# A change to a kernel

A Trainium2 kernel in raw Bass. Each change is traced through the code before it is run; then its result is given, and at the end why.

## The inputs

From the reference program:

~~~python
kernel_name = 'mk_early_fusion_d4_tok_img768_r4_f5456f'
~~~

The reference program's inputs, by name, type and shape:

~~~text
x: float32 [16, 1, 256, 256]
txt: float32 [16, 128, 192]
L0_tok_w: float32 [192, 1024]
L0_tok_b: float32 [192]
L0_attn_Wq: float32 [192, 192]
L0_attn_Wk: float32 [192, 192]
L0_attn_Wv: float32 [192, 192]
L0_ffn_router_w: float32 [8, 192]
L0_ffn_Wg: float32 [8, 768, 192]
L0_ffn_Wu: float32 [8, 768, 192]
L0_ffn_Wd: float32 [8, 192, 768]
L1_attn_Wqkv: float32 [576, 192]
L1_attn_Wproj: float32 [192, 192]
L1_attn_bproj: float32 [192]
L1_attn_s_q: float32 []
L1_attn_s_k: float32 []
L1_attn_s_v: float32 []
L1_attn_s_attn: float32 []
L1_attn_s_after: float32 []
L1_ffn_Wr: float32 [16, 192]
L1_ffn_W1: float32 [16, 192, 768]
L1_ffn_b1: float32 [16, 768]
L1_ffn_W2: float32 [16, 768, 192]
L1_ffn_b2: float32 [16, 192]
L2_attn_W_qkv: float32 [192, 576]
L2_attn_W_proj: float32 [192, 192]
L2_attn_b_proj: float32 [192]
L2_attn_gamma: float32 [192]
L2_attn_beta: float32 [192]
L2_attn_random_features: float32 [64, 16]
L2_ffn_weights_in: float32 [21, 192]
L2_ffn_weights_out: float32 [21, 192]
L3_attn_w_qkv: float32 [576, 192]
L3_attn_w_proj: float32 [192, 192]
L3_attn_b_proj: float32 [192]
L3_ffn_phi: float32 [64, 16, 192]
L3_ffn_ln_g: float32 [64, 192]
L3_ffn_ln_b: float32 [64, 192]
L3_ffn_w1: float32 [64, 192, 384]
L3_ffn_b1: float32 [64, 384]
L3_ffn_w2: float32 [64, 384, 192]
L3_ffn_b2: float32 [64, 192]
~~~

## The kernel

This version passes the check below. Parts that the changes do not touch are left out, as marked.

~~~python
from contextlib import ExitStack
import numpy as np
import concourse.bass as bass
from concourse import mybir
F32 = mybir.dt.float32
BF16 = mybir.dt.bfloat16
I32 = mybir.dt.int32
U32 = mybir.dt.uint32
ALU = mybir.AluOpType
ACT = mybir.ActivationFunctionType
AXX = mybir.AxisListType.X
B, N, D = 16, 192, 192
H2 = 96
TILES = 2 * B
T = B * N
LANES = 2
TURNS = B // LANES
# ... lines 18 to 21 left out
def ds(start, size):
    return bass.ds(start, size)
class Core:
    def __init__(self, nc, ctx):
        self.nc, self.ctx, self.sems = nc, ctx, []
# ... lines 27 to 31 left out
    def sb(self, name, shape, dt=F32, ctx=None):
        return (ctx or self.ctx).enter_context(self.nc.sbuf_tensor(name, shape, dt))
    def ps(self, name, shape, ctx, dt=F32):
# ... lines 35 to 46 left out
def embed(k, patchesT, tok_wT, tok_b, txt, visits):
# ... lines 48 to 50 left out
    with ExitStack() as ctx:
# ... lines 52 to 55 left out
        ones = k.sb("tok_ones", [1, 128], ctx=ctx)
# ... lines 57 to 59 left out
        turns = B // 2 // LANES
# ... lines 61 to 81 left out
        def _(pool):
# ... lines 83 to 87 left out
            nc.gpsimd.memset(ones[:], 1.0).then_inc(consts, 1)
            nc.gpsimd.memset(zeros[:], 0.0).then_inc(consts, 1)
        @block.tensor
        def _(pe):
            pe.wait_ge(w_in, 32)
            pe.wait_ge(consts, 3)
            with pe.Fori(0, turns) as i:
                for u in range(LANES):
                    pe.wait_ge(pat_in[u], i * 16 + 16)
                    pe.wait_ge(stored, i * LANES + u + 1)
                    pe.matmul(acc[u][:, 0:D], ones[:], bias[:], start=True, stop=False)
# ... lines 99 to 111 left out
def norm_stats(k, name, src=None):
    nc = k.nc
    x = k.h if src is None else src
    with ExitStack() as ctx:
        stats = k.sb(f"{name}_stats", [H2, TILES, 6], ctx=ctx)
        both, apart, squares, spread, within, var, std, warm = (
            k.sb(f"{name}_{x}", [H2, TILES], ctx=ctx) for x in ("both", "apart", "squares", "spread", "within", "var", "std", "warm"))
# ... lines 119 to 121 left out
        def _(dve):
            nc.vector.memset(warm[:], 1.0).then_inc(warmed, 1)
# ... lines 124 to 131 left out
            nc.vector.tensor_scalar(k.mean[:], both[:], 0.5, None, ALU.mult)
            nc.vector.scalar_tensor_tensor(out=spread[:], in0=apart[:], scalar=0.25, in1=apart[:],
                                           op0=ALU.mult, op1=ALU.mult)
            nc.vector.tensor_scalar(within[:], squares[:], 1.0 / D, EPS, ALU.mult, ALU.add).then_inc(stepped, 1)
            dve.wait_ge(stepped, 3)
            nc.vector.tensor_tensor(var[:], spread[:], within[:], ALU.add).then_inc(varied, 1)
# ... lines 138 to 140 left out
        def _(act):
            act.wait_ge(warmed, 1)
            nc.scalar.activation(std[:], warm[:], ACT.Sqrt).then_inc(warmed, 1)
            act.wait_ge(warmed, 2)
            act.wait_ge(varied, 1)
            nc.scalar.activation(std[:], var[:], ACT.Sqrt).then_inc(rooted, 1)
def normed_rows(k, out, i, u):
    for t in range(2):
        at = ds((i * LANES + u) * 2 + t, 1)
        last = k.nc.vector.tensor_scalar(out[:, t:t + 1, :], k.h[:, at, :], k.mean[:, at], k.rstd[:, at],
                                         ALU.subtract, ALU.mult)
# ... lines 152 to 160 left out
def attention0(k, WqT, WkT, WvT):
    nc, h = k.nc, k.h
    with ExitStack() as ctx:
# ... lines 164 to 169 left out
        bank = [[k.ps(f"a0_bank{u}{j}", [128, 512], ctx) for j in range(4)] for u in range(LANES)]
        S = {x: k.sem(f"a0_{x}") for x in (
            "w_in", "rows", "turned", "xT", "qkv", "qT", "kT", "v", "scores", "nmax", "prob", "probs_turned",
            "probT", "out", "den", "rden", "added")}
# ... lines 174 to 219 left out
        def _(act):
            with act.Fori(0, TURNS) as i:
# ... lines 222 to 228 left out
                for u in range(LANES):
                    act.wait_ge(S["nmax"], i * LANES + u + 1)
                    for t in range(2):
                        last = nc.scalar.activation(prob[u][:, t, :], view(u, 0)[:, t, :], ACT.Exp,
# ... lines 233 to 235 left out
        def _(dve):
            with dve.Fori(0, TURNS) as i:
# ... lines 238 to 245 left out
                for u in range(LANES):
                    dve.wait_ge(S["probs_turned"], i * LANES + u + 1)
                    nc.vector.tensor_copy(probT[u][:], view(u, 1)).then_inc(S["probT"], 1)
                    nc.vector.tensor_scalar(den[u][:], psum_[u][:], float(D) ** 0.5, None, ALU.mult).then_inc(S["den"], 1)
                    dve.wait_ge(S["den"], i * LANES + u + 1)
                    nc.vector.reciprocal(rden[u][:], den[u][:]).then_inc(S["rden"], 1)
                for u in range(LANES):
# ... lines 253 to 255 left out
                    for t in range(2):
                        nc.vector.scalar_tensor_tensor(out=h[:, ds(t0 + t, 1), :], in0=view(u, 2)[:, t:t + 1, :],
                                                       scalar=rden[u][:, t:t + 1], in1=h[:, ds(t0 + t, 1), :],
                                                       op0=ALU.mult, op1=ALU.add)
# ... lines 260 to 319 left out
def route(k, name, logits, gate, wts, place_of, expert_of, E, probs_first):
    nc = k.nc
    NT = tiles_of(E)
    MOST = T // ROWS
    with ExitStack() as ctx:
# ... lines 325 to 328 left out
        iota_i, tri, ones = small("iota_i", NT, I32), small("tri", H2), small("ones", H2)
# ... lines 330 to 341 left out
        before = k.ps(f"{name}_before", [128, 512], ctx)
# ... lines 343 to 353 left out
        def _(pool):
            nc.gpsimd.iota(iota_i[:], pattern=[[1, NT]], base=0, channel_multiplier=0).then_inc(counted, 1)
            nc.gpsimd.memset(ones[:], 1.0).then_inc(counted, 1)
            pool.wait_ge(counted, 2)
            nc.gpsimd.affine_select(out=tri[:], in_=ones[:], compare_op=ALU.is_gt, fill=0.0, base=0,
                                    pattern=[[1, H2]], channel_multiplier=-1).then_inc(counted, 1)
        @block.scalar
        def _(act):
            act.wait_ge(to_exp, 1)
            if probs_first:
                nc.scalar.activation(cand[:], shifted[:], ACT.Exp).then_inc(exped, 1)
            else:
                nc.scalar.activation(e[:], gap[:], ACT.Exp).then_inc(exped, 1)
        @block.tensor
        def _(pe):
# ... lines 369 to 371 left out
            pe.matmul(total[0:H2, 0:TILES * E], ones[:], flat, start=True, stop=True).then_inc(summed, 1)
        @block.vector
        def _(dve):
# ... lines 375 to 389 left out
            nc.vector.tensor_scalar(fills[:], iota[:, 0:MOST], float(ROWS), None, ALU.mult)
            link(nc.vector.tensor_scalar(iota_less[:], iota[:, 0:E], float(E), None, ALU.subtract))
            x = logits
            if probs_first:
# ... lines 394 to 399 left out
                link(nc.vector.tensor_tensor(score[:], cand[:], over_experts(rden), ALU.mult))
                x = score
            for r in range(2):
# ... lines 403 to 405 left out
                link(nc.vector.tensor_tensor(cand[:], same[:], over_tiles(iota_less), ALU.mult))
                link(nc.vector.tensor_reduce(place[r][:], cand[:], AXX, ALU.min))
                link(nc.vector.tensor_tensor(hot[r][:], over_tiles(iota_less), over_experts(place[r]), ALU.is_equal))
                if r == 0:
                    link(nc.vector.scalar_tensor_tensor(out=rest[:], in0=hot[0][:], scalar=-1e30, in1=x[:],
                                                        op0=ALU.mult, op1=ALU.add))
                    x = rest
            nc.vector.tensor_tensor(mask[:], hot[0][:], hot[1][:], ALU.add).then_inc(masked, 1)
            if not probs_first:
# ... lines 415 to 419 left out
                link(nc.vector.tensor_tensor(wts[1][:], wts[0][:], e[:], ALU.mult))
            link(nc.vector.tensor_tensor(part[:], hot[1][:], over_experts(wts[1]), ALU.mult))
            link(nc.vector.tensor_tensor(same[:], hot[0][:], over_experts(wts[0]), ALU.mult))
# ... lines 423 to 435 left out
            link(nc.vector.scalar_tensor_tensor(out=rank[:], in0=over_tiles(begin), scalar=float(ROWS), in1=other[:],
                                                op0=ALU.mult, op1=ALU.add))
            for r in range(2):
                link(nc.vector.tensor_tensor(cand[:], hot[r][:], rank[:], ALU.mult))
# ... lines 440 to 501 left out
def experts(k, name, visits, answers, expert_of, E, w_in1, w_in2, w_down, b1):
    nc = k.nc
    gated = w_in2 is not None
    NT = tiles_of(E)
    RC = ROWS // 128
    with ExitStack() as ctx:
# ... lines 508 to 521 left out
        turned, copied, lifted, gates, hidden, lowered, outed = (
            k.sem(f"{name}_v{x}") for x in ("turned", "copied", "lifted", "gates", "hidden", "lowered", "outed"))
# ... lines 524 to 540 left out
        def _(pe):
            with pe.Fori(0, NT // 2) as i:
# ... lines 543 to 549 left out
                for r in range(2):
# ... lines 551 to 553 left out
                    for j in range(FC):
# ... lines 555 to 559 left out
                        last.then_inc(lifted, 1)
# ... lines 561 to 570 left out
        def _(act):
            with act.Fori(0, NT // 2) as i:
# ... lines 573 to 575 left out
                for r in range(2):
                    n = i * 2 + r
                    for j in range(FC):
                        act.wait_ge(lifted, n * FC + j + 1)
# ... lines 580 to 582 left out
                        else:
                            nc.scalar.activation(hid[r][:, j, :], pg[j % 3][:, 0:ROWS], ACT.Gelu,
# ... lines 585 to 592 left out
        def _(dve):
            for at, (of, ahead) in enumerate(((stored[0], 16), (stored[1], 16), (lowered, 2), (outed, 2), (hidden, 3))):
                nc.vector.memset(out[0][:, 0, at:at + 1], 0.0).then_inc(of, ahead)
            with dve.Fori(0, NT // 2) as i:
                for r in range(2):
                    n = i * 2 + r
                    if gated:
                        for j in range(FC):
                            dve.wait_ge(gates, n * FC + j + 1)
                            nc.vector.tensor_tensor(hid[r][:, j, :], silu[j % 2][:], pg[j % 3][:, ROWS:2 * ROWS],
                                                    ALU.mult).then_inc(hidden, 1)
# ... lines 604 to 608 left out
def collect(k, name, answers, wts, place_of, parts=4):
    nc, h = k.nc, k.h
    with ExitStack() as ctx:
# ... lines 612 to 624 left out
        def _(dve):
            for p in range(parts):
                at = slice(p * n, p * n + n)
                dve.wait_ge(come[p], 32 * n)
                for r in range(2):
                    nc.vector.tensor_tensor(got[r][:, at, :], got[r][:, at, :],
                                            wts[r][:, at].unsqueeze(2).broadcast_to([H2, n, D]), ALU.mult).then_inc(scaled, 1)
# ... lines 632 to 677 left out
def attention1(k, wqk_src, wv_src, wproj_src, bias_src, steps_src):
    nc, h = k.nc, k.h
    LO, HI, TOP = -4.0, 3.0, 7.0
    with ExitStack() as ctx:
# ... lines 682 to 699 left out
        bank = [k.ps(f"a1_bank{u}", [128, 4, 512], ctx) for u in range(LANES)]
        S = {x: k.sem(f"a1_{x}") for x in (
            "loaded", "consts", "biased", "rows", "turned", "xT", "qkv", "scaled", "clipped", "qkv_ready", "scores",
            "at_scaled", "at_clipped", "at_ready", "out", "o_scaled", "o_clipped", "o_ready", "o_turned",
            "oT", "projected")}
# ... lines 705 to 786 left out
        def _(dve):
# ... lines 788 to 791 left out
            nc.vector.tensor_scalar(fac[:, 0:1], s[:, 0:1], s[:, 1:2], DH ** -0.5 / N, ALU.mult, ALU.mult)
            nc.vector.tensor_scalar(fac[:, 2:3], s[:, 3:4], s[:, 2:3], None, ALU.mult).then_inc(S["clipped"], LANES)
            dve.wait_ge(S["consts"], 1)
            dve.wait_ge(S["clipped"], LANES)
            nc.vector.tensor_scalar(fac[:, 1:2], fac[:, 0:1], inv[:, 3:4], None, ALU.mult)
            nc.vector.tensor_scalar(fac[:, 3:4], fac[:, 2:3], inv[:, 4:5], None, ALU.mult).then_inc(S["consts"], 1)
            with dve.Fori(0, TURNS) as i:
# ... lines 799 to 821 left out
                for u in range(LANES):
# ... lines 823 to 825 left out
                    nc.vector.scalar_tensor_tensor(out=hb, in0=both(u, 1), scalar=s[0:H2, 4:5], in1=hb,
                                                   op0=ALU.mult, op1=ALU.add)
VA = DH + 1
def attention3(k, wqk_src, wv_src, wproj_src, bias_src):
    nc, h = k.nc, k.h
    SCALE = DH ** -0.5
    with ExitStack() as ctx:
# ... lines 833 to 844 left out
        bank = [k.ps(f"a3_bank{u}", [128, 4, 512], ctx) for u in range(LANES)]
        S = {x: k.sem(f"a3_{x}") for x in (
            "loaded", "biased", "ones", "rows", "turned", "xT", "qkv", "qkv_copied", "scores", "top", "below",
# ... lines 848 to 862 left out
        def _(pool):
            for u in range(LANES):
                nc.gpsimd.memset(v[u][:], 1.0).then_inc(S["ones"], 1)
# ... lines 866 to 915 left out
        def _(act):
            act.wait_ge(S["ones"], LANES)
            with act.Fori(0, TURNS) as i:
# ... lines 919 to 927 left out
                for r in range(ROUNDS):
                    for u in range(LANES):
                        act.wait_ge(S["below"], (i * ROUNDS + r) * LANES + u + 1)
                        nc.scalar.activation(prob[u][:], below[u][:], ACT.Exp, scale=SCALE).then_inc(S["prob"], 1)
# ... lines 932 to 938 left out
        def _(dve):
            with dve.Fori(0, TURNS) as i:
# ... lines 941 to 952 left out
                for u in range(LANES):
# ... lines 954 to 956 left out
                    nc.vector.tensor_tensor(o[u][:].rearrange("p t (h e) -> p t h e", h=HEADS),
                                            sums(u)[:, :, :, 0:DH],
                                            rden[u][:].unsqueeze(3).broadcast_to([H2, 2, HEADS, DH]),
                                            ALU.mult).then_inc(S["o"], 1)
# ... lines 961 to 968 left out
def attention2(k, wqkv_src, feat_src, wproj_src, bias_src):
    nc, cent = k.nc, k.cent
    EPS_N = 1e-6 * FEATURES
    with ExitStack() as ctx:
# ... lines 973 to 986 left out
        bank = [k.ps(f"a2_bank{u}", [128, 4, 512], ctx) for u in range(LANES)]
        S = {x: k.sem(f"a2_{x}") for x in (
            "loaded", "preset", "rows", "turned", "xT", "qkv", "copied", "q_feat", "qp", "k_feat", "kp", "kv_sums",
            "kv", "out", "den", "rden", "o", "o_turned", "oT", "projected", "y")}
# ... lines 991 to 1063 left out
        def _(act):
            act.wait_ge(S["preset"], 2 * LANES)
            with act.Fori(0, TURNS) as i:
# ... lines 1067 to 1077 left out
                for u in range(LANES):
                    act.wait_ge(S["q_feat"], i * LANES + u + 1)
                    nc.scalar.activation(qp[u][:].rearrange("p (b a) n -> p b (a n)", a=2),
                                         bank[u][:, 0:3, 0:2 * N], ACT.Exp).then_inc(S["qp"], 1)
                for u in range(LANES):
                    act.wait_ge(S["k_feat"], i * LANES + u + 1)
                    nc.scalar.activation(kp[u][:].rearrange("p t (e n) -> p (t e) n", e=2),
                                         bank[u][0:H2, :, 0:384], ACT.Exp).then_inc(S["kp"], 1)
# ... lines 1086 to 1089 left out
        def _(dve):
            dve.wait_ge(S["preset"], 2 * LANES)
            with dve.Fori(0, TURNS) as i:
# ... lines 1093 to 1099 left out
                for u in range(LANES):
# ... lines 1101 to 1105 left out
                    nc.vector.tensor_tensor(o[u][:].rearrange("p t (h e) -> p t h e", h=HEADS),
                                            sums(u)[:, :, :, 0:DH],
                                            rden[u][:].unsqueeze(3).broadcast_to([H2, 2, HEADS, DH]),
                                            ALU.mult).then_inc(S["o"], 1)
# ... lines 1110 to 1115 left out
def add_normed(k, gamma_src, beta_src, parts=4):
    nc, h, cent = k.nc, k.h, k.cent
    with ExitStack() as ctx:
# ... lines 1119 to 1136 left out
        def _(dve):
            for p in range(parts):
                for t in range(p * n, p * n + n):
                    last = nc.vector.tensor_scalar(scaled[:, t, :], cent[:, t, :], k.mean[:, t:t + 1], k.rstd[:, t:t + 1],
                                                   ALU.subtract, ALU.mult)
                last.then_inc(scaled_, 1)
            dve.wait_ge(loaded, 32)
            for p in range(parts):
                at = slice(p * n, p * n + n)
                dve.wait_ge(scaled_, p + 1)
                nc.vector.tensor_tensor(cent[:, at, :], scaled[:, at, :], gamma[:].unsqueeze(1).broadcast_to([H2, n, D]),
                                        ALU.mult).then_inc(grown, 1)
# ... lines 1149 to 1155 left out
def walk_tree(k, logits, coeff):
    nc = k.nc
    LAST = NODES - 1
    with ExitStack() as ctx:
# ... lines 1160 to 1166 left out
        def _(eng):
            nc.scalar.activation(act[:], logits[:], ACT.Gelu).then_inc(gelued, 1)
        @block.vector
        def _(dve):
# ... lines 1171 to 1181 left out
            while first <= LAST:
                end = min(2 * first + 1, NODES)
                here = slice(first, end)
                link(tt(got[:, :, here], seen[:, :, here], act[:, :, here], ALU.mult))
                whole = min(end, (NODES - 1) // 2)
                if whole > first:
                    up = slice(first, whole)
                    lo, hi = 2 * first + 1, 2 * whole + 1
                    for x, out in ((seen, seen), (got, coeff)):
                        link(tt(out[:, :, lo + 1:hi:2], x[:, :, up], right[:, :, up], ALU.mult))
# ... lines 1192 to 1200 left out
            link(nc.vector.scalar_tensor_tensor(out=coeff[:, :, LAST:NODES], in0=act[:, :, LAST:NODES],
                                                scalar=float(DEPTH - 1 - level), in1=coeff[:, :, LAST:NODES],
                                                op0=ALU.mult, op1=ALU.add))
# ... lines 1204 to 1212 left out
QUARTERS = 4
QE = EXPERTS3 // QUARTERS
QS = SLOTS // QUARTERS
QC = QS // 128
HID3 = 2 * D
HC3 = HID3 // 128
RING = 4
XA = D + 1
def slots_prepare(k, phiT, xnT, phi, token_low):
    nc = k.nc
    EPS_PHI = 1e-6
    with ExitStack() as ctx:
# ... lines 1225 to 1229 left out
        bank = [k.ps(f"sp_bank{u}", [128, 4, 512], ctx) for u in range(LANES)]
        S = {x: k.sem(f"sp_{x}") for x in ("loaded", "squared", "normed", "step", "rooted", "scaled", "ones", "rows",
# ... lines 1232 to 1235 left out
        @block.sync
        def _(sp):
            sp.dma_start(raw[:], halves(phiT)).then_inc(S["loaded"], 16)
        @block.scalar
        def _(act):
            act.wait_ge(S["loaded"], 16)
            nc.scalar.activation(sq[:], raw[:], ACT.Square).then_inc(S["squared"], 1)
            act.wait_ge(S["normed"], 1)
            nc.scalar.activation(root[:], norm[:], ACT.Sqrt).then_inc(S["rooted"], 1)
            with act.Fori(0, TURNS) as i:
                for u in range(LANES):
                    act.wait_ge(S["turned"], i * LANES + u + 1)
                    act.wait_ge(S["kept"], i * LANES + u + 1)
                    nc.scalar.activation(xT[u][:], split2(bank[u][0:H2, 0, 0:2 * D]), ACT.Copy).then_inc(S["xT"], 1)
        @block.gpsimd
        def _(pool):
            nc.gpsimd.memset(spare[:], 0.0).then_inc(S["kept"], LANES)
            with pool.Fori(0, TURNS) as i:
                for u in range(LANES):
                    b = i * LANES + u
                    pool.wait_ge(S["xT"], b + 1)
                    nc.gpsimd.tensor_copy(xnT[:, :, ds(b * N, N)], xT[u][:]).then_inc(S["kept"], 1)
        @block.tensor
        def _(pe):
            with pe.Fori(0, TURNS) as i:
                for u in range(LANES):
                    pe.wait_ge(S["rows"], i * LANES + u + 1)
                    turn(pe, k, bank[u][0:H2, 0, :], rows[u]).then_inc(S["turned"], 1)
                for u in range(LANES):
                    pe.wait_ge(S["scaled"], 1)
                    pe.wait_ge(S["xT"], i * LANES + u + 1)
                    for t in range(2):
                        for s in range(2):
                            for d in range(2):
                                last = pe.matmul(bank[u][0:H2, 2 * t + s, :], xT[u][:, d, t * H2:t * H2 + H2],
                                                 phi[:, d, s * 512:s * 512 + 512], start=(d == 0), stop=(d == 1))
                    last.then_inc(S["logits"], 1)
                for u in range(LANES):
                    pe.wait_ge(S["low"], i * LANES + u + 1)
                    for t in range(2):
                        last = pe.matmul(bank[u][:, 0, t * H2:t * H2 + H2], low[u][:, t:t + 1].broadcast_to([H2, 128]),
                                         k.ident[0:H2, 0:H2], start=True, stop=True)
                    last.then_inc(S["spread"], 1)
        @block.vector
        def _(dve):
            dve.wait_ge(S["squared"], 1)
            nc.vector.tensor_reduce(scale[:], sq[:].rearrange("c a (n p) -> c a p n", p=PER), AXX, ALU.add).then_inc(S["step"], 1)
            dve.wait_ge(S["step"], 1)
            nc.vector.tensor_scalar(norm[:], scale[:], EPS_PHI, None, ALU.add).then_inc(S["normed"], 1)
            dve.wait_ge(S["rooted"], 1)
            nc.vector.reciprocal(scale[:], root[:]).then_inc(S["step"], 1)
            dve.wait_ge(S["step"], 2)
            for a in range(2):
                last = nc.vector.tensor_tensor(phi[:, a, :].rearrange("c (n p) -> c n p", p=PER),
                                               raw[:, a, :].rearrange("c (n p) -> c n p", p=PER),
                                               scale[:, a, :].unsqueeze(1).broadcast_to([H2, EXPERTS3, PER]), ALU.mult)
            last.then_inc(S["scaled"], 1)
            with dve.Fori(0, TURNS) as i:
                for u in range(LANES):
                    dve.wait_ge(S["kept"], i * LANES + u + 1)
                    normed_rows(k, rows[u], i, u).then_inc(S["rows"], 1)
                for u in range(LANES):
                    dve.wait_ge(S["logits"], i * LANES + u + 1)
                    nc.vector.tensor_reduce(low[u][:], bank[u][0:H2, :, :].rearrange("p (t s) n -> p t s n", t=2),
                                            mybir.AxisListType.XY, ALU.max, negate=True).then_inc(S["low"], 1)
                for u in range(LANES):
                    dve.wait_ge(S["spread"], i * LANES + u + 1)
                    nc.vector.tensor_copy(token_low[:, ds(i * LANES + u, 1), :], bank[u][:, 0:1, 0:N]).then_inc(S["spread_kept"], 1)
def slots_ffn(k, a):
    nc, h, cent = k.nc, k.h, k.cent
    with ExitStack() as ctx:
        xnT = k.sb("s_xnT", [H2, 2, T], ctx=ctx)
        phi = k.sb("s_phi", [H2, 2, SLOTS], ctx=ctx)
        token_low = k.sb("s_token_low", [128, B, N], ctx=ctx)
        slots_prepare(k, a["phiT"], xnT, phi, token_low)
        def lanes(name, shape, dt=F32):
            return [k.sb(f"s_{name}{u}", shape, dt, ctx=ctx) for u in range(LANES)]
        quarter = k.sb("s_quarter", [H2, 2, QS], ctx=ctx)
        combine = k.sb("s_combine", [128, B, QC, N], ctx=ctx)
        rowsT = k.sb("s_rowsT", [H2, 2, QE, B, PER], ctx=ctx)
# ... lines 1316 to 1321 stand in the diff
        w2 = [k.sb(f"s_w2_{r}", [128, HC3, D], ctx=ctx) for r in range(RING)]
        rows, xT = lanes("rows", [H2, 2, D]), lanes("xT", [H2, 2, N])
        slot_low = lanes("slot_low", [128, QC])
        dispT, disp = lanes("dispT", [128, QC, N]), lanes("disp", [H2, 2, QS])
        stats, mv = lanes("stats", [128, QC, 6]), lanes("mv", [128, QC, 2])
        ssum, ssq, var, rstd = (lanes(x, [128, QC]) for x in ("ssum", "ssq", "var", "rstd"))
        work = lanes("work", [128, HC3, B * PER])
        hid = work
        normed, comb = ([w[:].rearrange("p c n -> p (c n)")[:, at * QC * D:(at + 1) * QC * D].rearrange(
            "p (c n) -> p c n", c=QC) for w in work] for at in range(2))
        xa = yT = disp
        ys = lanes("ys", [128, QC, XA])
        bank = [k.ps(f"s_bank{u}", [128, 4, 512], ctx) for u in range(LANES)]
        S = {x: k.sem(f"s_{x}") for x in (
            "small", "ones", "cleared", "quarter", "xT", "rows", "logits", "slot_low", "c_shifted", "dispT", "disp_turned",
            "disp", "slots", "step", "aggr", "var", "rstd", "normed", "normed_turned", "rowsT",
            "affine", "lifted", "hid", "lowered", "outT", "yT", "comb", "y_turned", "ys", "summed",
            "added", "finish")}
        loaded = [k.sem(f"s_loaded{r}") for r in range(RING)]
        block = ctx.enter_context(nc.Block())
        def pair(u, j, rows=128, n=N):
            return bank[u][0:rows, j, 0:2 * n].rearrange("p (a n) -> p a n", a=2)
        @block.sync
        def _(sp):
            for x, n in ((ln_g, "ln_g"), (ln_b, "ln_b"), (b2, "b2"), (b1, "b1")):
                sp.dma_start(x[:], a[n]).then_inc(S["small"], 16)
            with sp.Fori(0, EXPERTS3 // RING) as i:
                for r in range(RING):
                    e = i * RING + r
                    sp.wait_ge(S["lowered"], e + 1)
                    sp.dma_start(w1[r][:], a["w1"][ds(e, 1)].rearrange("o (a p) n -> p (o a) n", p=H2)).then_inc(loaded[r], 16)
                    sp.dma_start(w2[r][:], a["w2"][ds(e, 1)].rearrange("o (c p) n -> p (o c) n", p=128)).then_inc(loaded[r], 16)
        @block.gpsimd
        def _(pool):
            nc.gpsimd.memset(half[:], -0.5)
            for u in range(LANES):
                nc.gpsimd.memset(ys[u][:, :, D:XA], 1.0).then_inc(S["ones"], 1)
            pool.wait_ge(S["ones"], LANES)
            with pool.Fori(0, QUARTERS) as q:
                with pool.Fori(0, TURNS) as i:
                    for u in range(LANES):
                        n = q * B + i * LANES + u
                        pool.wait_ge(S["slots"], n + 1)
                        nc.gpsimd.tensor_copy(xT[u][:], xnT[:, :, ds((i * LANES + u) * N, N)]).then_inc(S["xT"], 1)
                    for u in range(LANES):
                        n = q * B + i * LANES + u
                        pool.wait_ge(S["var"], n + 1)
                        nc.gpsimd.tensor_tensor(rstd[u][:], var[u][:], half[:], ALU.pow).then_inc(S["rstd"], 1)
                with pool.Fori(0, TURNS) as i:
                    for u in range(LANES):
                        n = q * B + i * LANES + u
                        pool.wait_ge(S["summed"], n + 1)
                        pool.wait_ge(S["outT"], (q + 1) * QE)
                        nc.gpsimd.tensor_copy(comb[u][:], combine[:, ds(i * LANES + u, 1), :, :].rearrange(
                            "p o c n -> p (o c) n")).then_inc(S["comb"], 1)
        @block.tensor
        def _(pe):
            pe.wait_ge(S["ones"], LANES)
            with pe.Fori(0, QUARTERS) as q:
                with pe.Fori(0, TURNS) as i:
                    for u in range(LANES):
                        pe.wait_ge(S["quarter"], q + 1)
                        pe.wait_ge(S["xT"], q * B + i * LANES + u + 1)
                        for c in range(QC):
                            for d in range(2):
                                last = pe.matmul(pair(u, 0)[:, c, :], quarter[:, d, c * 128:c * 128 + 128], xT[u][:, d, :],
                                                 start=(d == 0), stop=(d == 1))
                        last.then_inc(S["logits"], 1)
                    for u in range(LANES):
                        pe.wait_ge(S["dispT"], q * B + i * LANES + u + 1)
                        for t in range(2):
                            for c in range(QC):
                                last = pe.transpose(pair(u, 1, H2, QS)[:, t, c * 128:c * 128 + 128],
                                                    dispT[u][:, c, t * H2:t * H2 + H2], k.ident[:])
                        last.then_inc(S["disp_turned"], 1)
                    for u in range(LANES):
                        pe.wait_ge(S["rows"], q * B + i * LANES + u + 1)
                        pe.wait_ge(S["disp"], q * B + i * LANES + u + 1)
                        for c in range(QC):
                            for t in range(2):
                                last = pe.matmul(pair(u, 2)[:, c, :], disp[u][:, t, c * 128:c * 128 + 128],
                                                 rows[u][:, t, :],
                                                 start=(t == 0), stop=(t == 1))
                        last.then_inc(S["slots"], 1)
                    for u in range(LANES):
                        pe.wait_ge(S["normed"], q * B + i * LANES + u + 1)
                        for d in range(2):
                            for c in range(QC):
                                last = pe.transpose(pair(u, 3, H2, QS)[:, d, c * 128:c * 128 + 128],
                                                    normed[u][:, c, d * H2:d * H2 + H2], k.ident[:])
                        last.then_inc(S["normed_turned"], 1)
                with pe.Fori(0, QE // RING) as i:
                    for pairs in range(RING // 2):
                        for r in (2 * pairs, 2 * pairs + 1):
                            pe.wait_ge(loaded[r], (q * (QE // RING) + i + 1) * 32)
                            pe.wait_ge(S["affine"], q * QE + i * RING + r + 1)
                            for c in range(HC3):
                                for d in range(2):
                                    last = pe.matmul(bank[r % 2][:, c // 2, c % 2 * 256:c % 2 * 256 + 256],
                                                     w1[r][:, d, c * 128:c * 128 + 128], xa[r % 2][:, d, :],
                                                     start=(d == 0), stop=(d == 1))
                            last.then_inc(S["lifted"], 1)
                        for r in (2 * pairs, 2 * pairs + 1):
                            n = q * QE + i * RING + r
                            pe.wait_ge(S["hid"], n + 1)
                            if pairs:
                                pe.wait_ge(S["outT"], n - 1)
                            for d in range(2):
                                for c in range(HC3):
                                    last = pe.matmul(pair(r % 2, 2, H2, 256)[:, d, :], w2[r][:, c, d * H2:d * H2 + H2],
                                                     hid[r % 2][:, c, :], start=(c == 0), stop=(c == HC3 - 1))
                            last.then_inc(S["lowered"], 1)
                with pe.Fori(0, TURNS) as i:
                    for u in range(LANES):
                        pe.wait_ge(S["yT"], q * B + i * LANES + u + 1)
                        for c in range(QC):
                            for d in range(2):
                                last = pe.transpose(pair(u, 0)[:, c, d * H2:d * H2 + H2],
                                                    yT[u][:, d, c * 128:c * 128 + 128], k.ident[0:H2, 0:H2])
                        last.then_inc(S["y_turned"], 1)
                    for u in range(LANES):
                        pe.wait_ge(S["ys"], q * B + i * LANES + u + 1)
                        pe.wait_ge(S["comb"], q * B + i * LANES + u + 1)
                        for t in range(2):
                            for c in range(QC):
                                last = pe.matmul(pair(u, 1, H2, XA)[:, t, :], comb[u][:, c, t * H2:t * H2 + H2],
                                                 ys[u][:, c, :], start=(c == 0), stop=(c == QC - 1))
                        last.then_inc(S["summed"], 1)
# ... lines 1450 to 1456 stand in the diff
                        act.wait_ge(S["c_shifted"], n + 1)
                        for c in range(QC):
                            last = nc.scalar.activation(dispT[u][:, c, :], pair(u, 0)[:, c, :], ACT.Exp,
                                                        bias=slot_low[u][:, c:c + 1], accum_out=ssum[u][:, c:c + 1])
                        last.then_inc(S["dispT"], 1)
                    for u in range(LANES):
                        at = combine[:, ds(i * LANES + u, 1), :, :]
                        nc.scalar.activation(at, at, ACT.Exp)
                    for u in range(LANES):
                        act.wait_ge(S["normed_turned"], q * B + i * LANES + u + 1)
# ... lines 1467 to 1472 stand in the diff
                        act.wait_ge(S["lifted"], 2 + n + 1)
                        act.wait_ge(S["lowered"], RING - 2 + n + 1)
                        for c in range(HC3):
                            last = nc.scalar.activation(hid[r % 2][:, c, :], bank[r % 2][:, c // 2, c % 2 * 256:c % 2 * 256 + 256],
                                                        ACT.Gelu, bias=b1[:, c, ds(n, 1)])
                        last.then_inc(S["hid"], 1)
                with act.Fori(0, TURNS) as i:
                    for u in range(LANES):
                        act.wait_ge(S["y_turned"], q * B + i * LANES + u + 1)
                        nc.scalar.activation(ys[u][:, :, 0:D], pair(u, 0), ACT.Copy).then_inc(S["ys"], 1)
        @block.vector
        def _(dve):
            nc.vector.memset(cent[:], 0.0)
            nc.vector.memset(total[:], 0.0).then_inc(S["cleared"], 1)
            nc.vector.memset(ssum[0][:], 0.0).then_inc(S["slots"], LANES)
            nc.vector.memset(ssum[1][:], 0.0).then_inc(S["summed"], LANES)
            nc.vector.memset(ssq[0][:], 0.0).then_inc(S["lowered"], RING)
# ... lines 1490 to 1495 stand in the diff
                for d in range(2):
                    last = nc.vector.tensor_scalar(rowsT[:, d, ds(i * RING + r, 1), :, :].rearrange("c o b p -> c (o b p)"),
                                                   pair(r % 2, 2, H2, 256)[:, d, :], b2[:, d, ds(n, 1)], None, ALU.add)
                last.then_inc(S["outT"], 1)
            with dve.Fori(0, QUARTERS) as q:
                nc.vector.tensor_copy(quarter[:], phi[:, :, ds(q * QS, QS)]).then_inc(S["quarter"], 1)
                with dve.Fori(0, TURNS) as i:
                    for u in range(LANES):
                        normed_rows(k, rows[u], i, u).then_inc(S["rows"], 1)
                        dve.wait_ge(S["logits"], q * B + i * LANES + u + 1)
                        nc.vector.tensor_reduce(slot_low[u][:], pair(u, 0), AXX, ALU.max, negate=True)
                        nc.vector.tensor_tensor(combine[:, ds(i * LANES + u, 1), :, :].rearrange("p o c n -> p (o c) n"), pair(u, 0),
                                                token_low[:, ds(i * LANES + u, 1), :].broadcast_to([128, QC, N]),
                                                ALU.add).then_inc(S["c_shifted"], 1)
                    for u in range(LANES):
                        dve.wait_ge(S["disp_turned"], q * B + i * LANES + u + 1)
                        nc.vector.tensor_copy(disp[u][:], pair(u, 1, H2, QS)).then_inc(S["disp"], 1)
                    for u in range(LANES):
                        n = q * B + i * LANES + u
                        dve.wait_ge(S["slots"], LANES + n + 1)
                        for c in range(QC):
                            last = nc.vector.bn_stats(stats[u][:, c, :], pair(u, 2)[:, c, :])
                        last.then_inc(S["step"], 1)
                        dve.wait_ge(S["step"], n + 1)
                        nc.vector.scalar_tensor_tensor(out=ssq[u][:], in0=ssum[u][:], scalar=EPS, in1=ssum[u][:],
                                                       op0=ALU.mult, op1=ALU.mult)
                        for c in range(QC):
                            last = nc.vector.bn_aggr(mv[u][:, c, :], stats[u][:, c, :])
                        last.then_inc(S["aggr"], 1)
                    for u in range(LANES):
                        n = q * B + i * LANES + u
                        dve.wait_ge(S["aggr"], n + 1)
                        nc.vector.tensor_tensor(var[u][:], mv[u][:, :, 1], ssq[u][:], ALU.add).then_inc(S["var"], 1)
                    for u in range(LANES):
                        n = q * B + i * LANES + u
                        dve.wait_ge(S["rstd"], n + 1)
                        for c in range(QC):
# ... lines 1533 to 1551 stand in the diff
                        nc.vector.tensor_copy(yT[u][:].rearrange("c a (n p) -> c (a n) p", p=PER),
                                              rowsT[:, :, :, ds(i * LANES + u, 1), :].rearrange("c a n o p -> c (a n) (o p)"),
                                              ).then_inc(S["yT"], 1)
                    for u in range(LANES):
                        n = q * B + i * LANES + u
                        dve.wait_ge(S["summed"], LANES + n + 1)
                        at = ds((i * LANES + u) * 2, 2)
                        got = pair(u, 1, H2, XA)
                        nc.vector.tensor_tensor(cent[:, at, :], cent[:, at, :], got[:, :, 0:D], ALU.add)
                        nc.vector.tensor_tensor(total[:, at], total[:, at], got[:, :, D], ALU.add).then_inc(S["added"], 1)
            dve.wait_ge(S["added"], QUARTERS * B)
            nc.vector.reciprocal(rtotal[:], total[:]).then_inc(S["finish"], 1)
            dve.wait_ge(S["finish"], 1)
            nc.vector.tensor_tensor(cent[:], cent[:], rtotal[:].unsqueeze(2).broadcast_to([H2, TILES, D]),
                                    ALU.mult).then_inc(S["finish"], 1)
            dve.wait_ge(S["finish"], 2)
            nc.vector.tensor_tensor(h[:], h[:], cent[:], ALU.add)
def load_h(k, a):
    s = k.sem("inj")
    with k.nc.Block() as block:
        @block.sync
        def _(sp):
            sp.dma_start(k.h[:], a["inject"].rearrange("b (a p) d -> p (b a) d", p=H2)).then_inc(s, 16)
            sp.wait_ge(s, 16)
def build(nc, a, out, stages=99, inject=None):
    with ExitStack() as ctx:
        k = Core(nc, ctx)
        rows = tiles_of(16) * ROWS
        visits = nc.dram_tensor("visits", (rows, D), F32, kind="Internal").ap()
        steps = [
            lambda: embed(k, a["patchesT"], a["L0_tok_wT"], a["L0_tok_b"], a["txt"], visits),
            lambda: norm_stats(k, "n0"),
            lambda: attention0(k, a["L0_attn_WqT"], a["L0_attn_WkT"], a["L0_attn_WvT"]),
            lambda: norm_stats(k, "n1"),
            lambda: moe(k, "f0", 8, visits, a["L0_ffn_router_wT"], a["L0_ffn_WgT"], a["L0_ffn_WuT"], a["L0_ffn_WdT"], None, None),
            lambda: norm_stats(k, "n2"),
            lambda: attention1(k, a["L1_attn_WqkT"], a["L1_attn_WvT"], a["L1_attn_WprojT"], a["L1_attn_bproj"], a["L1_attn_steps"]),
            lambda: norm_stats(k, "n3"),
            lambda: moe(k, "f1", 16, visits, a["L1_ffn_WrT"], a["L1_ffn_W1"], None, a["L1_ffn_W2"], a["L1_ffn_b1"], a["L1_ffn_b2"]),
            lambda: norm_stats(k, "n4"),
            lambda: attention2(k, a["L2_attn_Wqkv"], a["L2_attn_features"], a["L2_attn_Wproj"], a["L2_attn_b_proj"]),
            lambda: norm_stats(k, "n5", src=k.cent),
            lambda: add_normed(k, a["L2_attn_gamma"], a["L2_attn_beta"]),
            lambda: norm_stats(k, "n6"),
            lambda: tree_ffn(k, a["L2_ffn_weights_inT"], a["L2_ffn_weights_out"]),
            lambda: norm_stats(k, "n7"),
            lambda: attention3(k, a["L3_attn_WqkT"], a["L3_attn_WvT"], a["L3_attn_WprojT"], a["L3_attn_b_proj"]),
            lambda: norm_stats(k, "n8"),
            lambda: slots_ffn(k, a),
        ]
        if inject is not None:
            steps = [lambda: embed(k, a["patchesT"], a["L0_tok_wT"], a["L0_tok_b"], a["txt"], visits), lambda: load_h(k, a)] + steps[inject:]
        for step in steps[:stages]:
            step()
            if len(nc.free_semaphores) < 60:
                k.layer_done()
        stored = k.sem("out_stored")
        block = ctx.enter_context(nc.Block())
        @block.sync
        def _(sp):
            sp.dma_start(out.rearrange("b (a p) d -> p (b a) d", p=H2), k.h[:]).then_inc(stored, 16)
            sp.wait_ge(stored, 16)
def layout(x):
    x = {n: np.asarray(v) for n, v in x.items()}
    P, G = 32, 8
    img = x["x"].reshape(B, G, P, G, P)
    a = {
        "patchesT": img.transpose(2, 4, 0, 1, 3).reshape(P * P, B * G * G),
        "txt": x["txt"],
        "L0_tok_wT": x["L0_tok_w"].T,
        "L0_tok_b": x["L0_tok_b"].reshape(1, D),
    }
    for n in ("Wq", "Wk", "Wv"):
        a[f"L0_attn_{n}T"] = x[f"L0_attn_{n}"].T
    for n in ("router_w", "Wg", "Wu", "Wd"):
        a[f"L0_ffn_{n}T"] = np.swapaxes(x[f"L0_ffn_{n}"], -1, -2)
    a["L1_ffn_WrT"] = x["L1_ffn_Wr"].T
    a["L1_ffn_b1"] = x["L1_ffn_b1"].reshape(16, FC, 128).transpose(0, 2, 1)
    for n in ("W1", "W2", "b2"):
        a[f"L1_ffn_{n}"] = x[f"L1_ffn_{n}"]
    def padded(w):
        z = np.zeros((2 * HEADS, 32, D), w.dtype)
        z[:, 0:DH] = w.reshape(2 * HEADS, DH, D)
# ... lines 1635 to 1654 left out
    for n, c in (("ln_g", H2), ("ln_b", H2), ("b1", 128), ("b2", H2)):
# ... lines 1656 to 1659 left out
def kernel(**inputs):
# ... lines 1661 to 1666 left out
    out = nc.dram_tensor("out", (B, N, D), F32, kind="ExternalOutput").ap()
# ... lines 1668 to 1670 left out
~~~

## The check

Each version is built for the chip and then run in the instruction-level simulator with its race detector on. The run must end, and the outputs must be finite and agree with the reference within bounds. A version can fail by a data race, a semaphore race, a deadlock, NaN or inf, wrong values, a read of memory that it has not written, or a refusal by the build. The simulator fills memory that was never written with NaN and refuses most reads of bytes that still belong to an earlier tile.

## Change 1, to the kernel above

~~~diff
--- before.py
+++ after.py
@@ -1316,6 +1316,7 @@
         total = k.sb("s_total", [H2, TILES], ctx=ctx)
         rtotal = k.sb("s_rtotal", [H2, TILES], ctx=ctx)
         half = k.sb("s_half", [128, QC], ctx=ctx)
+        warm = k.sb("s_warm", [128, 1], ctx=ctx)
         ln_g, ln_b, b2 = (k.sb(f"s_{n}", [H2, 2, EXPERTS3], ctx=ctx) for n in ("ln_g", "ln_b", "b2"))
         b1 = k.sb("s_b1", [128, HC3, EXPERTS3], ctx=ctx)
         w1 = [k.sb(f"s_w1_{r}", [H2, 2, HID3], ctx=ctx) for r in range(RING)]
@@ -1371,7 +1372,7 @@
                     for u in range(LANES):
                         n = q * B + i * LANES + u
                         pool.wait_ge(S["summed"], n + 1)
-                        pool.wait_ge(S["outT"], (q + 1) * QE)
+                        pool.wait_ge(S["outT"], 2 + (q + 1) * QE)
                         nc.gpsimd.tensor_copy(comb[u][:], combine[:, ds(i * LANES + u, 1), :, :].rearrange(
                             "p o c n -> p (o c) n")).then_inc(S["comb"], 1)
         @block.tensor
@@ -1424,8 +1425,7 @@
                         for r in (2 * pairs, 2 * pairs + 1):
                             n = q * QE + i * RING + r
                             pe.wait_ge(S["hid"], n + 1)
-                            if pairs:
-                                pe.wait_ge(S["outT"], n - 1)
+                            pe.wait_ge(S["outT"], n + 1)
                             for d in range(2):
                                 for c in range(HC3):
                                     last = pe.matmul(pair(r % 2, 2, H2, 256)[:, d, :], w2[r][:, c, d * H2:d * H2 + H2],
@@ -1450,7 +1450,9 @@
         @block.scalar
         def _(act):
             act.wait_ge(S["small"], 64)
+            act.wait_ge(S["ones"], LANES)
             with act.Fori(0, QUARTERS) as q:
+                nc.scalar.activation(warm[:], half[:, 0:1], ACT.Exp)
                 with act.Fori(0, TURNS) as i:
                     for u in range(LANES):
                         n = q * B + i * LANES + u
@@ -1467,6 +1469,7 @@
                         nc.scalar.activation(rowsT[:, :, :, ds(i * LANES + u, 1), :].rearrange("c a n o p -> c (a n) (o p)"),
                                              bank[u][0:H2, 3, :].rearrange("c (n p) -> c n p", p=PER),
                                              ACT.Copy).then_inc(S["rowsT"], 1)
+                nc.scalar.activation(warm[:], half[:, 0:1], ACT.Gelu)
                 with act.Fori(0, QE // RING) as i:
                     for r in range(RING):
                         n = q * QE + i * RING + r
@@ -1488,8 +1491,17 @@
             nc.vector.memset(ssum[1][:], 0.0).then_inc(S["summed"], LANES)
             nc.vector.memset(ssq[0][:], 0.0).then_inc(S["lowered"], RING)
             nc.vector.memset(ssq[1][:], 0.0).then_inc(S["lifted"], 2)
+            nc.vector.memset(var[0][:], 0.0).then_inc(S["outT"], 2)
             dve.wait_ge(S["small"], 64)
             dve.wait_ge(S["cleared"], 1)
+            def put_inputs(q, i, r):
+                e = q * QE + i * RING + r
+                dve.wait_ge(S["lifted"], e + 1)
+                for d in range(2):
+                    last = nc.vector.tensor_scalar(xa[r % 2][:, d, :],
+                                                   rowsT[:, d, ds(i * RING + r, 1), :, :].rearrange("c o b p -> c (o b p)"),
+                                                   ln_g[:, d, ds(e, 1)], ln_b[:, d, ds(e, 1)], ALU.mult, ALU.add)
+                last.then_inc(S["affine"], 1)
             def put_outputs(q, i, r):
                 n = q * QE + i * RING + r
                 dve.wait_ge(S["lowered"], RING + n + 1)
@@ -1533,22 +1545,24 @@
                             last = nc.vector.tensor_scalar(normed[u][:, c, :], pair(u, 2)[:, c, :],
                                                            mv[u][:, c, 0:1], rstd[u][:, c:c + 1], ALU.subtract, ALU.mult)
                         last.then_inc(S["normed"], 1)
-                with dve.Fori(0, QE // RING) as i:
+                dve.wait_ge(S["rowsT"], (q + 1) * B)
+                for r in range(2):
+                    put_inputs(q, 0, r)
+                with dve.Fori(0, QE // RING - 1) as i:
                     for r in range(RING):
-                        e = q * QE + i * RING + r
-                        dve.wait_ge(S["rowsT"], (q + 1) * B)
-                        dve.wait_ge(S["lifted"], e + 1)
-                        for d in range(2):
-                            last = nc.vector.tensor_scalar(xa[r % 2][:, d, :],
-                                                           rowsT[:, d, ds(i * RING + r, 1), :, :].rearrange("c o b p -> c (o b p)"),
-                                                           ln_g[:, d, ds(e, 1)], ln_b[:, d, ds(e, 1)], ALU.mult, ALU.add)
-                        last.then_inc(S["affine"], 1)
+                        put_inputs(q, i, r + 2)
                         if r % 2:
-                            for s in range(r - 1, r + 1):
-                                put_outputs(q, i, s)
+                            put_outputs(q, i, r - 1)
+                            put_outputs(q, i, r)
+                for r in range(RING):
+                    if r + 2 < RING:
+                        put_inputs(q, QE // RING - 1, r + 2)
+                    if r % 2:
+                        put_outputs(q, QE // RING - 1, r - 1)
+                        put_outputs(q, QE // RING - 1, r)
                 with dve.Fori(0, TURNS) as i:
                     for u in range(LANES):
-                        dve.wait_ge(S["outT"], (q + 1) * QE)
+                        dve.wait_ge(S["outT"], 2 + (q + 1) * QE)
                         nc.vector.tensor_copy(yT[u][:].rearrange("c a (n p) -> c (a n) p", p=PER),
                                               rowsT[:, :, :, ds(i * LANES + u, 1), :].rearrange("c a n o p -> c (a n) (o p)"),
                                               ).then_inc(S["yT"], 1)
~~~

### Trace

1. Hunks in diff order.
 - New SBUF tensor `warm`, [128,1] F32.
 - Pool wait on `outT` before `comb` becomes `2 + (q+1)*QE`.
 - PE: the lowering into `pair(r % 2, 2)` always waits `outT >= n+1`, where it waited `n-1` only for the second pair.
 - ACT: waits `ones >= LANES`, then Exp of `half` into `warm` at each quarter's start.
 - ACT: Gelu of `half` into `warm` before the expert loop.
 - DVE: `memset(var[0])` adds 2 to `outT`; `put_inputs` is defined (reads `rowsT`, writes `xa[r % 2]`, increments `affine`).
 - DVE: the expert loop becomes a prologue of two inputs, a loop of `QE // RING - 1` trips with inputs two ahead, and an unrolled tail; the `yT` wait gains 2.

2. Sizes. The lowered free size is 256, viewed in `rowsT` as B*PER, so PER = 16. `disp` serves as `xa`, so QS = 256; QC = 2, QE = 16, EXPERTS3 = 64, RING = 4, HC3 = 3. The DVE loop has 3 trips.

3. Does each expert get exactly one input and one output? Prologue: 0, 1. Trip i=0: inputs 2, 3, 4, 5. Trip i=1: 6 to 9. Trip i=2: 10 to 13. Tail: `r + 2 < RING` holds for r=0,1, giving 14, 15. Outputs: 0 to 3, 4 to 7, 8 to 11, then the tail with i=3 gives 12 to 15. Sixteen each, ascending. The largest `rowsT` index is 15, inside bounds. `(r+2) % 2` equals `r % 2`, so the parity PE reads with `xa[r % 2]` is preserved. For r=4,5, `e` stays `q*16 + i*4 + r`, so `ln_g` is indexed correctly.

4. Can an early input overwrite `xa` while PE still reads it? `dve.wait_ge(S["lifted"], e + 1)` with 2 preset: e=2 needs 3, so lift 0 is complete. e=5 needs 6, so lift 3 is complete. In quarter 1, e=16 needs 17, meaning lift 14. Each is the previous lift to read that buffer. At a quarter's start the buffer was `disp`, read by the slots matmuls; DVE has already passed `slots >= LANES + n + 1` for every n there.

5. Is `rowsT` read before its output replaces it? Input e always precedes output e in DVE order, and output e waits `lowered >= 4 + e + 1`, which descends from lift e, `affine` e. Inputs two ahead touch other slots. ACT's writes are covered by `dve.wait_ge(S["rowsT"], (q + 1) * B)`, now hoisted before the prologue; once reached, it holds for the whole quarter.

6. PSUM `bank[r%2][2]`. Formerly `affine` for the next ring came only after the outputs; now expert 4's input is issued before output 2. Could lowering 4 overwrite result 2? `pe.wait_ge(S["outT"], n + 1)` for n=4 needs 5, and with preset 2 that is outputs 0, 1, 2. For n=5, 6 means outputs 0 to 3. For n=0, 1 is met by the preset. For n=16, 17 means outputs 0 to 14; for n=63, 64 means 0 to 61. So expert n-2 has always been read out. At a quarter's start the bank last held the slots result, read by DVE's normed operations; `affine` is incremented later on DVE's strict FIFO queue, and PE waits for it.

7. Banks 0 and 1 of each lane: lift 2 follows lowering 1 on PE, which waited `hid >= 2`, so Gelu has read both. Lift 4 follows lowering 3, `hid >= 4`. Across lanes the banks differ. The later `pair(u, 0)` write for `y_turned` follows all lowerings, hence all `hid`.

8. Cycle check, first trips. DVE inputs 0, 1 run from the preset. PE lifts 0, 1; DVE input 2 needs lift 0, input 3 needs lift 1; both occur. ACT hid 0 needs lifted 3 and lowered 3 (preset 4); hid 1 likewise with 4. PE lowers 0 and 1 with `outT` 1 and 2 preset. DVE outputs 0, 1. PE lifts 2, 3 on `affine` 3, 4; DVE input 4 needs lift 2, input 5 lift 3. PE lowering 2 needs output 0, already issued before input 4. Lowering 3 needs output 1. Outputs 2, 3 follow. Lift 4 waits on `w1[0]`, whose SP wait is `lowered >= 5`, lowering 0. The middle repeats by four. In the tail, inputs 14, 15 need lifts 12, 13, which need inputs 12, 13 from trip i=2; outputs 12, 13 follow, lowering 14 needs output 12, then outputs 14, 15. No cycle.

9. `outT` final per quarter: 2+16(q+1). Pool and DVE waits match, 18 to 66. A leftover unadjusted wait? The printed ones are pool, PE and DVE. ACT's visible lines have none; the unchanged part of its quarter head is not fully printed. All increments come from DVE, in queue order, so no two engines compete for the count.

10. `comb` shares `work` with `hid`. With the full 2+16(q+1), output 15 is complete, thus lowering 15 has read `hid`. It also places the pool read of `combine` after ACT's in-place Exp, since all `hid` follow that Exp on ACT.

11. `memset(var[0])` is issued before any use. The first real write waits `aggr` on the same engine, long afterwards; pool reads `var` only after `S["var"]`. F32 in SBUF, legal.

12. `half` has a new reader. Who writes it, and is ACT ordered? `nc.gpsimd.memset(half[:], -0.5)` carries no increment; the two `ys` memsets behind it do, and ACT waits `ones >= LANES`. The Trainium skill (GPSIMD page, instruction dispatch) warns that consecutive Pool instructions are no barrier between cores, but each core takes the next only after finishing its own share, and completion needs all eight cores. All three memsets cover 128 partitions, so completion of `ys` implies every core finished `half`. Two `ones` increments exist, so the wait is reachable, with no dependence on ACT.

13. `warm` is written twice per quarter and read by nobody. Is write after write on ACT ordered? Between Exp and Gelu, ACT waits `normed_turned`, which descends from `dispT` increments issued after that Exp; between Gelu and the next Exp, `y_turned` descends from `hid`. Ordered through semaphores. Values are finite: exp(-0.5), gelu(-0.5). Shapes [128,1] agree. Table switching changes time only, since a load precedes each function that needs one.

14. Space: `warm` adds 4 bytes per partition before rounding. The printed slot tensors sum to about 151 KB; `h` and `cent` add 49 KB, giving roughly 201,000 of about 212,800 bytes. The unseen small constants would need some 11 KB to matter.

15. `yT` also reuses `xa`. Its first write waits all outputs, hence all lifts; later ones in the lane wait `summed`. Tail calls pass integers for i with q symbolic; `ds(14, 1)` is a plain slice, and `n`, `e` remain expressions.

16. Weighing. Counts, parities and the changed preset agree in all consumers printed. The riskiest new access is PE writing `bank[r%2][2]` for the next ring while an output is pending, closed by `pe.wait_ge(S["outT"], n + 1)`. Next is ACT reading `half`, closed by `act.wait_ge(S["ones"], LANES)` through Pool completion order. The forecast is a pass, with slight doubt about that uncounted memset.

Verdict before the run: it passes the check (chance of passing: 88 in 100).

### Result

The version passed the check.

## Why change 1 passed

A near version failed with a data race:

~~~text
PsumBankConflict: PSUM bank conflict (core 0): PE WRITE(s_bank0) and the earlier DVE READ(s_bank0) both use PSUM bank 2, partitions 0-31, and nothing orders them: the earlier instruction is DVE instruction #2183 and engine PE is only synchronized with DVE instructions through #2181.
[cut]
~~~

From that version to this one:

~~~diff
--- before.py
+++ after.py
@@ -1373,5 +1373,5 @@
                         n = q * B + i * LANES + u
                         pool.wait_ge(S["summed"], n + 1)
-                        pool.wait_ge(S["outT"], (q + 1) * QE)
+                        pool.wait_ge(S["outT"], 2 + (q + 1) * QE)
                         nc.gpsimd.tensor_copy(comb[u][:], combine[:, ds(i * LANES + u, 1), :, :].rearrange(
                             "p o c n -> p (o c) n")).then_inc(S["comb"], 1)
@@ -1426,6 +1426,5 @@
                             n = q * QE + i * RING + r
                             pe.wait_ge(S["hid"], n + 1)
-                            if pairs:
-                                pe.wait_ge(S["outT"], n - 1)
+                            pe.wait_ge(S["outT"], n + 1)
                             for d in range(2):
                                 for c in range(HC3):
@@ -1493,4 +1492,5 @@
             nc.vector.memset(ssq[0][:], 0.0).then_inc(S["lowered"], RING)
             nc.vector.memset(ssq[1][:], 0.0).then_inc(S["lifted"], 2)
+            nc.vector.memset(var[0][:], 0.0).then_inc(S["outT"], 2)
             dve.wait_ge(S["small"], 64)
             dve.wait_ge(S["cleared"], 1)
@@ -1563,5 +1563,5 @@
                 with dve.Fori(0, TURNS) as i:
                     for u in range(LANES):
-                        dve.wait_ge(S["outT"], (q + 1) * QE)
+                        dve.wait_ge(S["outT"], 2 + (q + 1) * QE)
                         nc.vector.tensor_copy(yT[u][:].rearrange("c a (n p) -> c (a n) p", p=PER),
                                               rowsT[:, :, :, ds(i * LANES + u, 1), :].rearrange("c a n o p -> c (a n) (o p)"),
~~~

The riskiest place is PSUM `pair(r % 2, 2, H2, 256)`. The change issues DVE's inputs two experts ahead: in trip 0, inputs 4 and 5 now come before outputs 2 and 3. PE's wait on `affine` for experts 4 and 5 therefore no longer shows that results 2 and 3 were read.

The line `pe.wait_ge(S["outT"], n + 1)` restores the order. With the preset of 2, n=4 needs 5, so outputs 0 to 2 are done; n=5 needs 6, so outputs 0 to 3. The reader of expert n-2, the same lane's last result, has always finished. The pool and DVE waits carry the same 2.

The near version waited only `if pairs:`, so lowerings 4 and 5 had no `outT` wait. Its message names a PE write against an earlier DVE read of `s_bank0`, bank 2, with PE synchronized through #2181 and the read at #2183. That is likely output 2's read, behind input 5; the message does not name the expert. In the passing kernel that gap was harmless, because each `affine` of a new ring followed the previous ring's outputs on DVE.

The deciding rule, unordered accesses by two engines to one bank and quadrant, is in the message and in the Trainium skill's PSUM page, which reports a hardware error and wrong data.

The trace in hindsight. Step 6 decided it: it asked whether lowering 4 could overwrite result 2 and closed that with the right count, 5 less the preset 2. Step 8's trips and step 9's totals, 18 to 66, recount correctly.

Step 14 is false in "some 11 KB": the printed slot tensors sum to 151,276 bytes, and with 49,152 for `h` and `cent` about 12,400 of about 212,800 bytes remain. The verdict is untouched.

Step 9 is false in saying that ACT's quarter head is not fully printed: the listing and the diff together show all of ACT's lines in `slots_ffn`, and none waits on `outT`, so its conclusion stands. Step 14 left open the small constants and the unprinted shapes of `h` and `cent`; the pass settles these for build and simulator. Step 12's argument on `half` was accepted by the simulator's run; on the chip it is not run and rests on the GPSIMD page.

To carry over. When a software pipeline issues the next inputs ahead of the pending outputs, check whether the input's semaphore had also been ordering the output's PSUM read before the bank's next matmul, and count the explicit wait that must replace it, including the first pair of each ring.
